# A change to a kernel

A Trainium2 kernel in raw Bass. Each change is traced through the code before it is run; then its result is given, and at the end why.

## The inputs

From the reference program:

~~~python
kernel_name = 'mk_conv_seq_d4_conv_nhwc384_r4_cfc780'
~~~

The reference program's inputs, by name, type and shape:

~~~text
x: float32 [16, 56, 56, 96]
L0_conv_mask_matrix: float32 [1024, 1, 49, 49]
L0_conv_norm1_scale: float32 [96]
L0_conv_norm1_bias: float32 [96]
L0_conv_qkv_w: float32 [96, 288]
L0_conv_qkv_b: float32 [288]
L0_conv_rel_bias_table: float32 [169, 12]
L0_conv_proj_w: float32 [96, 96]
L0_conv_proj_b: float32 [96]
L0_conv_norm2_scale: float32 [96]
L0_conv_norm2_bias: float32 [96]
L0_conv_mlp_w1: float32 [96, 384]
L0_conv_mlp_b1: float32 [384]
L0_conv_mlp_w2: float32 [384, 96]
L0_conv_mlp_b2: float32 [96]
L1_conv_norm1_w: float32 [96]
L1_conv_norm1_b: float32 [96]
L1_conv_qkv_w: float32 [96, 288]
L1_conv_qkv_b: float32 [288]
L1_conv_rel_bias_table: float32 [169, 12]
L1_conv_proj_w: float32 [96, 96]
L1_conv_proj_b: float32 [96]
L1_conv_norm2_w: float32 [96]
L1_conv_norm2_b: float32 [96]
L1_conv_mlp_w1: float32 [96, 384]
L1_conv_mlp_b1: float32 [384]
L1_conv_mlp_w2: float32 [384, 96]
L1_conv_mlp_b2: float32 [96]
L2_conv_norm1_w: float32 [96]
L2_conv_norm1_b: float32 [96]
L2_conv_qkv_w: float32 [288, 96]
L2_conv_qkv_b: float32 [288]
L2_conv_rel_bias_table: float32 [169, 12]
L2_conv_proj_w: float32 [96, 96]
L2_conv_proj_b: float32 [96]
L2_conv_norm2_w: float32 [96]
L2_conv_norm2_b: float32 [96]
L2_conv_fc1_w: float32 [384, 96]
L2_conv_fc1_b: float32 [384]
L2_conv_fc2_w: float32 [96, 384]
L2_conv_fc2_b: float32 [96]
L3_conv_ln1_g: float32 [96]
L3_conv_ln1_b: float32 [96]
L3_conv_qkv_w: float32 [96, 288]
L3_conv_qkv_b: float32 [288]
L3_conv_proj_w: float32 [96, 96]
L3_conv_proj_b: float32 [96]
L3_conv_rpb_table: float32 [169, 4]
L3_conv_ln2_g: float32 [96]
L3_conv_ln2_b: float32 [96]
L3_conv_fc1_w: float32 [96, 384]
L3_conv_fc1_b: float32 [384]
L3_conv_ln3_g: float32 [384]
L3_conv_ln3_b: float32 [384]
L3_conv_fc2_w: float32 [384, 96]
L3_conv_fc2_b: float32 [96]
~~~

## The kernel

This version passes the check below. Parts that the changes do not touch are left out, as marked.

~~~python
import numpy as np
import concourse.bass as bass
from concourse import mybir
from contextlib import ExitStack
F32 = mybir.dt.float32
ALU = mybir.AluOpType
ACT = mybir.ActivationFunctionType
AX = mybir.AxisListType
B, H, W, C = 16, 56, 56, 96
WS, SHIFT = 7, 3
N = WS * WS
NWR = H // WS
PAIRS_IMG = NWR * NWR // 2
ROW2 = 64
TOK = ROW2 + WS * WS
PAIR = 2 * N
IMGS = 4
GROUPS = B // IMGS
NP = IMGS * PAIRS_IMG
QUAD = 4
NQ = NP // QUAD
HID = 4 * C
HC = HID // 128
LAYERS = 4
EPS = 1e-5
HEADS = [12, 12, 12, 4]
KEYROW = 3 * N
# ... lines 28 to 31 left out
KEYS_A, KEYS_B = 2 * N + 25, 2 * N + 24
# ... lines 33 to 35 left out
P = 128
# ... lines 37 to 53 left out
    def __init__(self, index, count, offset=0, pairs=0, pair_count=None):
        self.base, self.count, self.offset = index, count, offset
        self.pairs, self.pair_count = pairs, pair_count
        self.static = isinstance(index, int)
# ... lines 58 to 61 left out
    def pair(self, d):
        return Unit(self.pairs, self.pair_count, self.offset * QUAD + d)
# ... lines 64 to 90 left out
def index_of_bias():
    at = np.stack(np.meshgrid(np.arange(WS), np.arange(WS), indexing="ij")).reshape(2, -1)
# ... lines 93 to 99 left out
    return np.roll(y.reshape(B, H, W, C), (SHIFT, SHIFT), axis=(1, 2))
def packed(inputs):
# ... lines 102 to 104 left out
    qkv, p, m1, m2, last, gains, bias = [], [], [], [], [], [], []
    for l in range(LAYERS):
# ... lines 107 to 122 left out
        rows = np.zeros((P, HEADS[l] * N), np.float32)
# ... lines 124 to 133 left out
def build(nc, d, x_in, out, vs):
    ctx = ExitStack()
    with ctx:
        def sb(name, shape):
            return ctx.enter_context(nc.sbuf_tensor(name, shape, F32))
        def sem(name):
            return ctx.enter_context(nc.semaphore(name))
# ... lines 141 to 143 left out
        rstd = sb("rstd", [PAIR, NP])
# ... lines 145 to 155 left out
        ident = sb("ident", [P, P])
        turn = sb("turn", [TOK, TOK])
# ... lines 158 to 167 left out
        bias = [sb(f"bias{l}", [P, 1 if l == 0 else 4, HEADS[l] * N]) for l in range(LAYERS)]
        xn = sb("xn", [PAIR, QUAD, C])
# ... lines 170 to 177 stand in the diff
        Vb = sb("Vb", [KEYS_B, 2, 2, 3, WIDE_B])
        Vl = sb("Vl", [PAIR, 2, 2, 2, 2 * QUAD * 25])
        rec = sb("rec", [TOK, QUAD * 12])
        Ot = sb("Ot", [TOK, QUAD, C])
# ... lines 182 to 184 left out
        G = sb("G", [P, 2, HC, QUAD * PAIR])
        mv3 = sb("mv3", [PAIR, QUAD, 2])
        sq3 = sb("sq3", [PAIR, QUAD])
# ... lines 188 to 195 stand in the diff
        shift3 = room[:, SHIFTS:SHIFTS + HC * P].rearrange("p (c q) -> p c q", c=HC)
        share3 = room[:, SHIFTS + HC * P:SHIFTS + (HC + 1) * P]
        Kfull = room[:, 0:2 * QUAD * PAIR].rearrange("p (s j n) -> p s j n", s=2, j=QUAD)
        mask4 = G[:, 0, 0, 0:4 * N].rearrange("p (a b) -> p a b", a=4)
        ps = ctx.enter_context(nc.psum_tensor("ps", [P, 8, 512], F32))
# ... lines 201 to 210 left out
        a_xn, a_t1, a_ht, a_v, a_vd, a_k, a_ke, a_q, a_qe = (sem(n) for n in (
            "xn_ready", "xnT_done", "hT_ready", "v_done", "v_dense_ready", "k_done", "k_ready", "q_done", "q_ready"))
        s_vw = sem("v_dense_written")
        s_vb = [sem("v_even_spread"), sem("v_odd_spread")]
        a_mb, a_sc, a_bi, a_mx, a_sub, a_exp, a_pt, a_pte = (sem(n) for n in (
            "bias_masked", "scores_done", "biased", "max_ready", "sub_ready", "exp_ready", "PT_done", "PT_ready"))
        a_pv, a_rec, a_o, a_ot, a_ote, a_y, a_res = (sem(n) for n in (
            "pv_done", "recip_ready", "o_ready", "OT_done", "OT_ready", "y_done", "residual_done"))
        s_mask = [sem("mask_even_loaded"), sem("mask_odd_loaded")]
        a_xc = sem("xn_centred")
# ... lines 221 to 223 left out
        (x_bn, x_agg, x_mv), (a_bn, a_agg, a_mv), (m_bn, m_agg, m_mv) = (
            [sem(f"{when}_{what}") for what in ("bn_stats_done", "bn_aggr_done", "mean_var_kept")]
# ... lines 226 to 235 left out
        m_xn, m_c2, m_t, m_h, m_w1, m_g, m_w2, m_res = (sem(n) for n in (
# ... lines 237 to 239 left out
            "ln3_squares_ready", "ln3_two_parts_added", "ln3_squares_added", "ln3_moments_kept",
            "ln3_mean_squared", "ln3_var_ready", "ln3_var_eps", "ln3_rstd"))
# ... lines 242 to 249 stand in the diff
        OTps = ps[0:C, Z_BANK, 0:QUAD * PAIR]
        Yps = ps[0:PAIR, Z_BANK, 0:QUAD * C]
        LAYER_WAITS = LAYERS * NP
        LAYER_QUADS = LAYERS * NQ
        RSTD_PHASES = 2 * LAYERS - 2
        def quad_steps(eng, base, body, full=4, first=0, last=NQ):
            skew, unroll = 2, 2
            pbase = base * QUAD if isinstance(base, int) else eng.snap(base * QUAD)
            for i in range(first - skew, first + full):
                body(Unit(0, base, i, 0, pbase), i, lambda d: first <= i + d < last)
            with eng.Fori(first + full, last - skew - unroll + 1, unroll) as r:
                n = eng.snap(base + r)
                r4 = eng.snap(r * QUAD)
                n4 = eng.snap(pbase + r4)
# ... lines 264 to 274 left out
        def rolled_steps(eng, base, body, last=NQ - 2):
# ... lines 276 to 305 left out
        def fill(eng, layer):
            base, attend, _, enter, norm, _ = layer(0, 0)
# ... lines 308 to 311 left out
        def all_layers(eng, layer, g):
            of_before = mlp_before = None
            for l in range(LAYERS):
                base, attend, mlp, enter, _, clear = layer(l, g)
# ... lines 316 to 339 left out
        def early(l, i):
            return i.static and i.index < 0
        def turned_at(l, i):
            bank = (4 if i.index == -1 else 0) if early(l, i) else X_BANK
            return ps[0:C, bank, 0:QUAD * PAIR]
# ... lines 345 to 350 left out
        def blocks_of(nh, par, w):
            if nh == 4:
                v = Vl[:, par, w, :, :].rearrange("p a (m j n) -> p a m j n", m=2, j=QUAD)
                return [(PAIR, PAIR * m, 2 * m, v[:, :, m]) for m in range(2)]
            va = Va[:, par, w, :, :].rearrange("p a (m j n) -> p a m j n", m=3, j=QUAD)
            vb = Vb[:, par, w, :, :].rearrange("p a (m j n) -> p a m j n", m=2, j=QUAD)
            out = []
            for m in range(2):
                out.append((KEYS_A, 5 * N * m, 5 * m, va[:, :, m]))
                out.append((KEYS_B, 5 * N * m + KEYS_A, 5 * m + 2, vb[:, :, m]))
            out.append((PAIR, 10 * N, 10, va[0:PAIR, 0:2, 2]))
            return out
# ... lines 363 to 369 left out
        def spread_count(l, g, i, t):
            return g * GROUP_READS + 16 * sum(READS[nh] for nh in HEADS[0:l]) * NQ // 2 + (
                i.index - t + 2) * (8 * READS[HEADS[l]])
        def stand(eng):
            eng.sem_inc(s_stand, 1)
        def waits(eng):
            def wait(s, p):
                if not (p.static and p.index < 0):
                    eng.wait_ge(s, p.done)
# ... lines 379 to 404 left out
        def _(sp):
# ... lines 406 to 415 left out
            for g in range(GROUPS):
                for l in range(LAYERS):
# ... lines 418 to 422 left out
                    def spread(i, j, on):
# ... lines 424 to 449 left out
                        if l == 0 and on(0):
                            masked = g * NP + i.index * QUAD + QUAD
                            sp.wait_ge(a_mb, masked if i.static else sp.snap(masked))
# ... lines 453 to 477 left out
        def _(pool):
# ... lines 479 to 482 left out
            def layer(l, g):
                xb = 0 if isinstance(g, int) else pool.snap((g % 2) * NP, min_val=0, max_val=NP)
                base = 0 if isinstance(g, int) else pool.snap(g * LAYER_QUADS + l * NQ)
# ... lines 486 to 496 left out
                def token_rstd(first, phase):
# ... lines 498 to 500 left out
                    pool.tensor_tensor(rstd[:, four], mv[:, four, 1], eps[:, :], ALU.add).then_inc(s_ve, 1)
                    pool.wait_ge(s_ve, count + 1)
                    stand(pool)
                    pool.tensor_tensor(rstd[:, four], rstd[:, four], neghalf[:, :], ALU.pow).then_inc(s_rstd, 1)
                    if l == LAYERS - 1:
                        minus = mean_count(first)
                        pool.tensor_tensor(nmr[:, four], mv[:, four, 0], negone[:, :], ALU.mult).then_inc(l_neg, 1)
                        pool.wait_ge(s_rstd, count + 1)
                        pool.wait_ge(l_neg, minus)
                        stand(pool)
                        pool.tensor_tensor(nmr[:, four], nmr[:, four], rstd[:, four], ALU.mult).then_inc(l_nmr, 1)
                wait = waits(pool)
                n = HEADS[l] * N
                def masked(quad, j, s):
                    if s == 0:
# ... lines 516 to 533 stand in the diff
                            pool.wait_ge(s_rstd, known if i.static else pool.snap(known))
                            if on(1):
                                wait(a_t1, i + 1)
# ... lines 537 to 547 stand in the diff
                            done = i - 3
                            wait(a_agg, done)
                            stand(pool)
                            pool.tensor_copy(mv[:, bass.ds(done.index * QUAD, QUAD), :],
                                             agg[:, (j + 1) % 2, :, :]).then_inc(a_mv, 1)
# ... lines 553 to 563 stand in the diff
                mwait = waits(pool)
                def mlp(i, j0, on):
# ... lines 566 to 570 left out
                    if on(1):
                        p = i + 1
                        mwait(m_xn, p)
                        v = x[:, bass.ds(xb + p.index * QUAD, QUAD), :]
                        b = c2[0:PAIR, l, :].unsqueeze(1).to_broadcast([PAIR, QUAD, C])
                        pool.tensor_tensor(v, v, b, ALU.add).then_inc(m_c2, 1)
# ... lines 577 to 579 left out
                    if l == LAYERS - 1 and on(0):
                        pool.wait_ge(l_sq, g * NQ + i.index + 1)
                        mwait(m_w2, i - 2)
                        pool.tensor_tensor(Gs[:, s, :], G2[:, 0, :], G2[:, 1, :], ALU.add).then_inc(l_half, 1)
                        pool.wait_ge(l_half, g * NQ + i.index + 1)
                        pool.tensor_tensor(Gs[:, s, :], Gs[:, s, :], G2[:, 2, :], ALU.add).then_inc(l_sum, 1)
# ... lines 586 to 598 left out
        def _(act):
# ... lines 600 to 608 left out
            load(act, bias[0][:, 0, :], d["bias0"])
            load(act, mask4[:, :, :].rearrange("p a b -> p (a b)"), d["mask4"])
            act.dma_start(room[:, 0:STAGED], d["bias"]).then_inc(s_braw, 16)
            act.wait_ge(s_const, n_const[0])
            act.wait_ge(s_memset, 2)
            def layer(l, g):
                xb = 0 if isinstance(g, int) else act.snap((g % 2) * NP, min_val=0, max_val=NP)
                base = 0 if isinstance(g, int) else act.snap(g * LAYER_QUADS + l * NQ)
                wait = waits(act)
                nh = HEADS[l]
                blocks = blocks_count(nh)
                def attend(i, j, on, slots=range(QUAD)):
                    o = (j + 1) % 2
                    def key_slot(a):
# ... lines 623 to 628 stand in the diff
                            act.wait_ge(s_nmr, g * 2 + (1 if i.static and i.index < 4 else 2))
                            if not i.static:
                                stand(act)
                            if on(1):
                                wait(a_t1, i + 1)
# ... lines 634 to 645 stand in the diff
                                key_slot(0)
# ... lines 647 to 661 stand in the diff
                                           ACT.Identity, bias=gb[:, l, 1:2],
                                           scale=gb[:, l, 0:1]).then_inc(a_ht, 1)
                        if s == 3 and on(-1):
# ... lines 665 to 676 stand in the diff
                    s = j0 % 2
                    if on(1):
# ... lines 679 to 681 left out
                        act.activation(h4[0:C, t, :, :].rearrange("p a b -> p (a b)"),
                                       ps[0:C, t, 0:QUAD * PAIR], ACT.Identity,
                                       bias=gb[:, l, 3:4], scale=gb[:, l, 2:3]).then_inc(m_h, 1)
                    if l == LAYERS - 1 and i.static and i.index == -2:
                        act.wait_ge(l_nmr, lbase + NQ // 2)
                        stand(act)
                    if l == LAYERS - 1 and i.static and i.index == 3:
                        act.wait_ge(l_nmr, lbase + NQ)
                        stand(act)
                    if l == LAYERS - 1 and on(2):
                        p = i + 2
                        mwait(m_t, i)
                        for j in range(QUAD):
                            pair = p.index * QUAD + j
                            at = bass.ds(pair, 1)
                            last = act.activation(xn4[:, s, j, :], x[:, xb + pair, :], ACT.Identity,
                                                  bias=nmr[:, at], scale=rstd[:, at])
                        last.then_inc(m_xn, 1)
                    if on(0):
                        mwait(m_w1, i)
                        mwait(m_w2, i - 2)
                        func = ACT.Gelu_apprx_tanh if l == 0 else ACT.Gelu
                        act.activation(G[:, s, :, :], ps[:, 2:2 + HC, 0:QUAD * PAIR], func).then_inc(m_g, 1)
                        if l == LAYERS - 1:
# ... lines 706 to 708 left out
                            act.activation(G2, G[:, s, :, :], ACT.Square).then_inc(l_sq, 1)
# ... lines 710 to 716 left out
        def _(pe):
# ... lines 718 to 727 left out
            def layer(l, g):
                base = 0 if isinstance(g, int) else pe.snap(g * LAYER_QUADS + l * NQ)
                wait = waits(pe)
                nh = HEADS[l]
                blocks = blocks_count(nh)
                Ops = outputs_of(nh)
                def busy(bank, times, wide=512):
                    for _ in range(times):
                        pe.matmul(ps[:, bank, 512 - wide:512], ident[:, :], w2[:, :, :, :].rearrange("p l c n -> p (l c n)")[:, 0:wide], start=True, stop=True)
# ... lines 737 to 745 left out
                def attend(i, j, on, slots=range(QUAD)):
                    t, o = j % 2, (j + 1) % 2
                    def project(dst, which):
                        at = slice(qkv_at(l, which), qkv_at(l, which + 1))
                        return pe.matmul(dst[0:at.stop - at.start, :], wqkv[:, at],
                                         hT[:, :, :, :].rearrange("p j w n -> p (j w n)"), start=True, stop=True)
                    def weigh(par, pairs):
                        pieces = [blocks_of(nh, par, w) for w in range(2)]
                        for p in pairs:
                            for b in range(blocks):
                                for w in range(2):
                                    rows, _, h, v = pieces[w][b]
                                    v = v[:, :, p]
                                    out = Ops[ROW2 * w:ROW2 * w + N, p, h:h + v.shape[1], :]
# ... lines 760 to 810 stand in the diff
                            if l == 0 and s in (0, 2):
                                average_of(g, 1, 0, s // 2)
                        if s == 0 and on(1):
                            wait(a_ht, i + 1)
                            if i.static and i.index == 0:
                                pe.wait_ge(s_ones, g * LAYERS + l + 1)
# ... lines 817 to 828 stand in the diff
                                pe.wait_ge(m_res, base - 1)
                            for p in range(QUAD):
# ... lines 831 to 836 stand in the diff
                            wait(a_o, i - 1)
                            if on(1):
                                wait(a_vd, i + 1)
# ... lines 840 to 856 stand in the diff
                    mwait(m_g, p)
                    mwait(m_res, p - 2)
                    if p.static and p.index == 0:
                        pe.wait_ge(a_res, base + NQ)
                    wide = C if l < LAYERS - 1 else C + 2
                    for j in range(QUAD):
                        for c in range(HC):
                            weights = w2[:, l, c, :] if l < LAYERS - 1 else w3[:, c, :]
                            last = pe.matmul(ps[0:PAIR, 6 + t, wide * j:wide * j + weights.shape[1]],
                                             G[:, t, c, PAIR * j:PAIR * (j + 1)], weights,
                                             start=(c == 0), stop=(c == HC - 1))
                    if l == LAYERS - 1:
                        pe.wait_ge(l_sum, lbase + p.index + 1)
                        for j in range(QUAD):
                            last = pe.matmul(ps[0:PAIR, 6 + t, wide * j + C + 1:wide * (j + 1)],
                                             Gs[:, t, PAIR * j:PAIR * (j + 1)], w3[:, 0, C:C + 1],
                                             start=True, stop=True)
                    last.then_inc(m_w2, 1)
# ... lines 875 to 907 left out
        def _(dve):
            def stats(u, half, at, n, t, bn):
                stand(dve)
                for j in range(n):
                    last = dve.bn_stats(bst[:, t, j, :], x[:, half + (at + j), :])
                last.then_inc(bn, 1)
            def aggregate(u, n, t, bn, ag):
                dve.wait_ge(bn, u.done)
                stand(dve)
                for j in range(n):
                    last = dve.bn_aggr(agg[:, t, j, :], bst[:, t, j, :])
                last.then_inc(ag, 1)
            def keep(u, at, n, t, ag, kept):
                dve.wait_ge(ag, u.done)
                dve.tensor_copy(mv[:, bass.ds(at, n), :], agg[:, t, 0:n, :]).then_inc(kept, 1)
# ... lines 923 to 955 left out
            for l in range(1, LAYERS):
                nh = HEADS[l]
                for v in range(4):
                    last = dve.tensor_tensor(bias[l][:, v, :].rearrange("p (h k) -> p h k", k=N),
# ... lines 960 to 963 left out
            def layer(l, g):
# ... lines 965 to 974 left out
                def image_views(part):
# ... lines 976 to 978 left out
                    pairs = slice(of.start * PAIRS_IMG, of.stop * PAIRS_IMG)
                    imb = imean[:, of].unsqueeze(2).to_broadcast([PAIR, of.stop - of.start, PAIRS_IMG])
                    return of, means, dev, pairs, imb
                def image_sums(group, k, part):
                    of, means, _, _, _ = image_views(part)
# ... lines 984 to 989 left out
                    dve.reduce_sum(isum[:, of], means, axis=AX.X).then_inc(s_avg, 1)
                def image_squares(group, k, part):
                    of, means, dev, pairs, imb = image_views(part)
                    at, ch = norm_index(group, k, part) * 4, norm_index(group, k, part) * 6
                    dve.wait_ge(s_avg, at + 2)
                    stand(dve)
                    dve.tensor_copy(imean[:, of], ps[0:PAIR, norm_bank(k, part), of]).then_inc(s_chain, 1)
                    dve.wait_ge(s_chain, ch + 1)
                    stand(dve)
                    dve.tensor_tensor(dev, means, imb, ALU.subtract).then_inc(s_chain, 1)
                    dve.wait_ge(s_chain, ch + 2)
                    stand(dve)
                    dve.tensor_tensor(vpe[:, pairs], vpe[:, pairs], vpe[:, pairs], ALU.mult).then_inc(s_chain, 1)
                    dve.wait_ge(s_chain, ch + 3)
                    stand(dve)
                    dve.tensor_tensor(vpe[:, pairs], vpe[:, pairs], mv[:, pairs, 1], ALU.add).then_inc(s_chain, 1)
                    dve.wait_ge(s_chain, ch + 4)
                    stand(dve)
                    dve.reduce_sum(isum[:, of], dev, axis=AX.X).then_inc(s_avg, 1)
                def image_var(group, k, part):
                    of, means, _, _, imb = image_views(part)
                    dve.wait_ge(s_avg, norm_index(group, k, part) * 4 + 4)
                    stand(dve)
                    dve.tensor_scalar(ivar[:, of], ps[0:PAIR, norm_bank(k, part), of], EPS, None,
                                      ALU.add).then_inc(s_nm, 1)
                    dve.tensor_copy(means, imb).then_inc(s_chain, 1)
                def image_scale(group, k, part):
                    of, _, dev, pairs, _ = image_views(part)
# ... lines 1018 to 1023 left out
                    if k == 0:
                        dve.scalar_tensor_tensor(nmr[:, pairs], mv[:, pairs, 0], -1.0, vpe[:, pairs], ALU.mult,
                                                 ALU.mult).then_inc(s_nmr, 1)
# ... lines 1027 to 1045 left out
                def clear():
                    dve.memset(ps[:, O_BANK, :], 1.0).then_inc(s_ones, 1)
                    dve.wait_ge(s_ones, g * LAYERS + l + 1)
                    stand(dve)
                def attend(i, j, on, slots=range(QUAD)):
                    t, o = j % 2, (j + 1) % 2
                    dense = Vd[:, 0:QUAD * (C + nh)].rearrange("p (h j n) -> p h j n", j=QUAD, n=dh + 1)[:, :, :, 0:dh]
                    if l > 0 and on(0):
# ... lines 1054 to 1089 stand in the diff
                            dve.reciprocal(rec[:, 0:QUAD * nh], outs[:, :, dh]).then_inc(a_rec, 1)
                            wait(a_rec, i - 1)
                            dve.tensor_tensor(
# ... lines 1093 to 1098 stand in the diff
                                written = (g * LAYER_QUADS + l * NQ + i.index + 1) * 16
# ... lines 1100 to 1113 stand in the diff
                next_count = NQ if known_group else dve.snap((g + 1) * NQ)
                def mlp(i, j0, on):
                    s = j0 % 2
                    o = (s + 1) % 2
                    if l == 0 and i.static:
# ... lines 1119 to 1122 left out
                        if i.index == 2:
                            image_squares(g, 1, 1)
# ... lines 1125 to 1152 left out
                    if last_layer and on(-2):
# ... lines 1154 to 1156 left out
                        for j in range(QUAD):
                            v = x[:, xb + p.index * QUAD + j, :]
                            at = (C + 2) * j
                            last = dve.scalar_tensor_tensor(v, ps[0:PAIR, 6 + s, at:at + C], r3[:, s, j:j + 1], v,
                                                            ALU.mult, ALU.add)
                        last.then_inc(m_res, 1)
                    if last_layer and on(-1):
# ... lines 1164 to 1167 left out
                        mwait(m_w2, p)
                        dve.tensor_copy(mv3[:, :, :], sums[:, :, C:C + 2]).then_inc(l_mv, 1)
                        dve.wait_ge(l_mv, known)
                        dve.tensor_tensor(sq3[:, :], mv3[:, :, 0], mv3[:, :, 0], ALU.mult).then_inc(l_m2, 1)
                        dve.wait_ge(l_m2, known)
                        dve.tensor_tensor(var3[:, :], mv3[:, :, 1], sq3[:, :], ALU.subtract).then_inc(l_var, 1)
                        dve.wait_ge(l_var, known)
                        dve.tensor_scalar(vp3[:, o, :], var3[:, :], 0.0, EPS, ALU.max, ALU.add).then_inc(l_vp, 1)
                    if not last_layer and on(-1):
                        p = i - 1
                        mwait(m_w2, p)
# ... lines 1179 to 1224 left out
~~~

## The check

Each version is built for the chip and then run in the instruction-level simulator with its race detector on. The run must end, and the outputs must be finite and agree with the reference within bounds. A version can fail by a data race, a semaphore race, a deadlock, NaN or inf, wrong values, a read of memory that it has not written, or a refusal by the build. The simulator fills memory that was never written with NaN and refuses most reads of bytes that still belong to an earlier tile.

## Change 1, to the kernel above

~~~diff
--- before.py
+++ after.py
@@ -170,8 +170,8 @@
         hT = sb("hT", [C + 1, QUAD, 2, N])
         QT = sb("QT", [P, 2, QUAD, PAIR])
         room = sb("room", [P, ROOM])
-        S = sb("S", [TOK, 2, 12 * N])
-        mx = sb("mx", [TOK, 2, 12])
+        S = sb("S", [TOK, QUAD, 12 * N])
+        mx = sb("mx", [TOK, QUAD, 12])
         PT = sb("PT", [KEYS_A, 4, 5, PAIR])
         Vd = sb("Vd", [PAIR, QUAD * 12 * 9])
         Va = sb("Va", [KEYS_A, 2, 2, 3, WIDE_A])
@@ -188,8 +188,8 @@
         var3 = sb("var3", [PAIR, QUAD])
         vp3 = sb("vp3", [PAIR, 2, QUAD])
         r3 = sb("r3", [PAIR, 2, QUAD])
-        masked_bias = G[0:TOK, :, :, :].rearrange("p a b c -> p (a b c)")[:, 0:24 * N].rearrange(
-            "p (s h n) -> p s h n", s=2, h=12)
+        masked_bias = G[0:TOK, :, :, :].rearrange("p a b c -> p (a b c)")[:, 0:QUAD * 12 * N].rearrange(
+            "p (s h n) -> p s h n", s=QUAD, h=12)
         Kbd = room[:, 0:2 * QUAD * 2 * KEYROW].rearrange("p (s j w a n) -> p s j w a n", s=2, j=QUAD, w=2, a=3)
         G2 = room[:, SQUARES:SQUARES + HC * QUAD * PAIR].rearrange("p (c q) -> p c q", c=HC)
         Gs = QT[:, :, :, :].rearrange("p s j q -> p s (j q)")
@@ -242,8 +242,9 @@
         s_w3 = sem("ln3_weights_scaled")
         s_w3ps = sem("ln3_weight_sums_done")
         block = ctx.enter_context(nc.Block())
-        Sps = ps[0:TOK, 0:4, 0:KEYROW]
-        Sps4 = ps[0:TOK, 0:4, 0:N]
+        def scores_of(nh, s):
+            wide = KEYROW if nh == 12 else N
+            return ps[0:TOK, 0:4, wide * (s % 2):wide * (s % 2 + 1)]
         PT_BANK = 4
         O_BANK, Z_BANK, X_BANK = 5, 6, 7
         Vps = ps[0:PAIR, Z_BANK, 0:4 * C]
@@ -516,18 +517,23 @@
                         loaded = (g * NQ + quad.index - j % 2 + 2) * 16
                         pool.wait_ge(s_mask[j % 2], loaded if quad.static else pool.snap(loaded))
                     masks_of = mask0[:, j % 2, s, :].unsqueeze(1).to_broadcast([TOK, 12, N])
-                    pool.tensor_tensor(masked_bias[:, s % 2, :, :],
+                    pool.tensor_tensor(masked_bias[:, s, :, :],
                                        bias[0][0:TOK, 0, :].rearrange("p (h k) -> p h k", k=N), masks_of,
                                        ALU.add).then_inc(a_mb, 1)
                 def attend(i, j, on, slots=range(QUAD)):
+                    def below(p):
+                        wait(a_mx, i.pair(p))
+                        v = S[:, p, 0:n].rearrange("p (h k) -> p h k", k=N)
+                        m = mx[:, p, 0:HEADS[l]].unsqueeze(2).to_broadcast([TOK, HEADS[l], N])
+                        pool.tensor_tensor(v, v, m, ALU.subtract).then_inc(a_sub, 1)
                     for s in slots:
-                        if l == 0 and s < 3 and on(0):
-                            masked(i, j, s + 1)
-                        if l == 0 and s == 3 and on(1):
-                            if early(l, i) and not isinstance(g, int):
-                                pool.wait_ge(m_w2, base - 1)
-                            masked(i + 1, j + 1, 0)
-                        if s == 0 and l > 0 and on(2):
+                        if s == 0 and on(0):
+                            below(0)
+                            if l == 0:
+                                wait(a_bi, i.pair(-1))
+                                masked(i, j, 3)
+                            below(1)
+                        if s == 1 and l > 0 and on(2):
                             ahead = i + 2
                             four = bass.ds(ahead.index * QUAD, QUAD)
                             known = (g * RSTD_PHASES + 2 * l - 2) * NQ + ahead.index + 1
@@ -537,11 +543,24 @@
                             pool.tensor_tensor(xn[:, :, :], x[:, bass.ds(xb + ahead.index * QUAD, QUAD), :],
                                                mv[:, four, 0:1].to_broadcast([PAIR, QUAD, C]),
                                                ALU.subtract).then_inc(a_xc, 1)
-                        if on(0):
-                            wait(a_mx, i.pair(s))
-                            v = S[:, s % 2, 0:n].rearrange("p (h k) -> p h k", k=N)
-                            m = mx[:, s % 2, 0:HEADS[l]].unsqueeze(2).to_broadcast([TOK, HEADS[l], N])
-                            pool.tensor_tensor(v, v, m, ALU.subtract).then_inc(a_sub, 1)
+                            wait(a_xc, i + 2)
+                            pool.tensor_tensor(xn[:, :, :], xn[:, :, :],
+                                               rstd[:, bass.ds((i + 2).index * QUAD, QUAD)].unsqueeze(2)
+                                               .to_broadcast([PAIR, QUAD, C]), ALU.mult).then_inc(a_xn, 1)
+                        if l == 0 and s == 2 and on(1):
+                            if early(l, i) and not isinstance(g, int):
+                                pool.wait_ge(m_w2, base - 1)
+                            wait(a_bi, i.pair(1))
+                            masked(i + 1, j + 1, 0)
+                            masked(i + 1, j + 1, 1)
+                        if s == 3 and on(0):
+                            below(2)
+                            below(3)
+                        if l == 0 and s == 3 and on(1):
+                            if early(l, i) and not isinstance(g, int):
+                                pool.wait_ge(m_w2, base)
+                            wait(a_bi, i.pair(2))
+                            masked(i + 1, j + 1, 2)
                         if l == 0 and s == 3 and i.static and i.index == NQ - 1:
                             image_rstd(g, 1, 0)
                         if s == 2 and on(-3):
@@ -553,11 +572,6 @@
                             if l > 0:
                                 wait(a_mv, done)
                                 token_rstd(Unit(done.index * QUAD, None), 2 * l - 1)
-                        if s == 0 and l > 0 and on(2):
-                            wait(a_xc, i + 2)
-                            pool.tensor_tensor(xn[:, :, :], xn[:, :, :],
-                                               rstd[:, bass.ds((i + 2).index * QUAD, QUAD)].unsqueeze(2)
-                                               .to_broadcast([PAIR, QUAD, C]), ALU.mult).then_inc(a_xn, 1)
                 def enter():
                     if l == 0:
                         pool.sem_inc(a_xc, NQ)
@@ -623,6 +637,14 @@
                         return act.activation(
                             Kbd[:, o, :, :, a, :].rearrange("p j w n -> p (j w) n"),
                             keys_at(l, i).rearrange("p (g n) -> p g n", n=N), ACT.Copy, scale=kmask[:, a:a + 1])
+                    def rise(quad, p):
+                        wait(a_sub, quad.pair(p))
+                        act.activation(S[:, p, 0:nh * N], S[:, p, 0:nh * N], ACT.Exp).then_inc(a_exp, 1)
+                    def turned(quad, p):
+                        rows = KEYS_A if nh == 12 else PAIR
+                        wait(a_pt, quad.pair(p))
+                        act.activation(PT[0:rows, p, 0:blocks, :].rearrange("p b q -> p (b q)"),
+                                       ps[0:rows, PT_BANK, 0:blocks * PAIR], ACT.Copy).then_inc(a_pte, 1)
                     for s in slots:
                         if l == 0 and s == 0 and on(2):
                             ahead = i + 2
@@ -634,12 +656,10 @@
                             at = bass.ds(ahead.index * QUAD, 1)
                             act.activation(xn[:, :, :], x[:, bass.ds(xb + ahead.index * QUAD, QUAD), :],
                                            ACT.Identity, bias=nmr[:, at], scale=vpe[:, at]).then_inc(a_xn, 1)
-                        e = (s + 1) % 2
-                        prior = i.pair(s - 1)
-                        has_prior = on(-1) if s == 0 else on(0)
-                        if has_prior:
-                            wait(a_sub, prior)
-                            act.activation(S[:, e, 0:nh * N], S[:, e, 0:nh * N], ACT.Exp).then_inc(a_exp, 1)
+                        if s == 0 and on(-1):
+                            rise(i - 1, 2)
+                            rise(i - 1, 3)
+                            turned(i - 1, 2)
                         if s == 0 and on(1):
                             wait(a_k, i + 1)
                             if nh == 12:
@@ -647,15 +667,23 @@
                             else:
                                 act.activation(Kfull[:, o, :, :].rearrange("p j n -> p (j n)"), keys_at(l, i),
                                                ACT.Copy).then_inc(a_ke, 1)
-                        if s == 1 and nh == 12 and on(1):
-                            key_slot(1)
+                        if s == 1 and on(-1):
+                            turned(i - 1, 3)
+                        if s == 1 and on(0):
+                            rise(i, 0)
                         if s == 1 and on(1):
                             wait(a_q, i + 1)
                             act.activation(QT[:, o, :, :].rearrange("p j n -> p (j n)"),
                                            queries_at(l, i), ACT.Copy,
                                            scale=float(C // nh) ** -0.5).then_inc(a_qe, 1)
+                        if s == 2 and on(0):
+                            rise(i, 1)
+                            turned(i, 0)
                         if s == 2 and nh == 12 and on(1):
+                            key_slot(1)
                             key_slot(2).then_inc(a_ke, 1)
+                        if s == 3 and on(0):
+                            turned(i, 1)
                         if s == 3 and on(2):
                             wait(a_t1, i + 2)
                             act.activation(hT[0:C, :, :, :].rearrange("p j w n -> p (j w n)"), turned_at(l, i),
@@ -665,12 +693,6 @@
                             wait(a_ot, i - 1)
                             act.activation(OT[0:C, :, :].rearrange("p j n -> p (j n)"), OTps,
                                            ACT.Copy).then_inc(a_ote, 1)
-                        if has_prior:
-                            rows = KEYS_A if nh == 12 else PAIR
-                            wait(a_pt, prior)
-                            act.activation(
-                                PT[0:rows, (s + 3) % 4, 0:blocks, :].rearrange("p b q -> p (b q)"),
-                                ps[0:rows, PT_BANK, 0:blocks * PAIR], ACT.Copy).then_inc(a_pte, 1)
                 mwait = waits(act)
                 lbase = g * NQ
                 def mlp(i, j0, on):
@@ -760,51 +782,49 @@
                                     last = pe.matmul(out, PT[0:rows, p, b, N * w:N * (w + 1)], v,
                                                      start=(nh == 4 or b % 2 == 0), stop=True, skip_group_check=True)
                         return last
-                    for s in slots:
-                        e = (s + 1) % 2
-                        prior, before = i.pair(s - 1), i.pair(s - 2)
-                        if isinstance(g, int):
-                            busy(2, 2 if s in (0, 3) else 1)
-                        if i.static and i.index == 0 and s == 1:
-                            busy(4, 3)
-                        if on(0):
-                            if s == 0:
-                                wait(a_ke, i)
-                                wait(a_qe, i)
-                            wait(a_bi, prior)
+                    def score(pairs):
+                        for s in pairs:
+                            out = scores_of(nh, s)
                             for k in range(4):
                                 rows = slice(GRP * k, GRP * (k + 1))
                                 for w in range(2):
                                     q = QT[rows, t, s, 0:ROW2] if w == 0 else QT[rows, t, s, N:PAIR]
                                     to = slice(0, ROW2) if w == 0 else slice(ROW2, TOK)
                                     if nh == 12:
-                                        keys, out = Kbd[rows, t, s, w, :, :].rearrange("p a n -> p (a n)"), Sps[to, k, :]
+                                        keys = Kbd[rows, t, s, w, :, :].rearrange("p a n -> p (a n)")
                                     else:
-                                        keys, out = Kfull[rows, t, s, N * w:N * (w + 1)], Sps4[to, k, :]
-                                    last = pe.matmul(out, q, keys, start=True, stop=True)
+                                        keys = Kfull[rows, t, s, N * w:N * (w + 1)]
+                                    last = pe.matmul(out[to, k, :], q, keys, start=True, stop=True)
                             last.then_inc(a_sc, 1)
-                        if s == 3 and on(2):
-                            if early(l, i) and i.index == -1:
-                                busy(4, 1)
-                            wait(a_xn, i + 2)
-                            if on(1) and not early(l, i):
-                                wait(a_ke, i + 1)
-                            for p in range(QUAD):
-                                last = pe.transpose(turned_at(l, i)[:, PAIR * p:PAIR * (p + 1)], xn[:, p, :],
-                                                    ident[0:PAIR, 0:PAIR])
-                            last.then_inc(a_t1, 1)
-                        if s == 3 and on(0):
-                            wait(a_pte, i.pair(1))
-                            wait(a_o, i - 1)
-                            spread = spread_count(l, g, i, t)
-                            pe.wait_ge(s_vb[t], spread if i.static else pe.snap(spread))
-                            weigh(t, (0, 1))
+                    def turn_pair(quad, p):
+                        wait(a_pte, quad.pair(p - 1))
+                        if i.static and i.index == 0 and p > 0:
+                            busy(4, 1)
+                        if i.static and on(-1) and not on(1):
+                            busy(4, 1, 256)
+                        wait(a_exp, quad.pair(p))
+                        for b, (rows, at, _, _) in enumerate(blocks_of(nh, 0, 0)):
+                            last = pe.transpose(ps[0:rows, PT_BANK, PAIR * b:PAIR * b + TOK],
+                                                S[:, p, at:at + rows], turn[:, :])
+                        last.then_inc(a_pt, 1)
+                    for s in slots:
+                        if isinstance(g, int):
+                            busy(2, 2 if s in (0, 3) else 1)
+                        if i.static and i.index == 0 and s == 1:
+                            busy(4, 3)
+                        if s == 0 and on(0):
+                            wait(a_ke, i)
+                            wait(a_qe, i)
+                            wait(a_bi, i.pair(-1))
+                            score((0, 1))
                         if s == 0 and on(-2):
                             wait(a_ote, i - 2)
                             for p in range(QUAD):
                                 last = pe.matmul(Yps[:, C * p:C * (p + 1)], OT[:, p, :], wp[:, l, :],
                                                  start=True, stop=True)
                             last.then_inc(a_y, 1)
+                        if s == 0 and on(-1):
+                            turn_pair(i - 1, 2)
                         if i.static and on(0) and not on(1):
                             if l > 0 or s == 0:
                                 busy(X_BANK, 1, 392)
@@ -817,12 +837,16 @@
                                 if l > 0:
                                     pe.wait_ge(m_res, base)
                             project(keys_at(l, i), 1).then_inc(a_k, 1)
+                        if s == 0 and on(-1):
+                            turn_pair(i - 1, 3)
                         if s == 1 and on(1):
                             wait(a_res, i - 2)
                             project(queries_at(l, i), 0).then_inc(a_q, 1)
                         if s == 1 and on(-1):
                             wait(a_pte, (i - 1).pair(3))
                             weigh(o, (2, 3)).then_inc(a_pv, 1)
+                        if s == 1 and on(0):
+                            turn_pair(i, 0)
                         if s == 2 and on(1):
                             wait(a_qe, i + 1)
                             if early(l, i) and not isinstance(g, int):
@@ -831,6 +855,20 @@
                                 last = pe.matmul(Vps[:, C * p:C * (p + 1)], hT[:, p, :, :].rearrange("p w n -> p (w n)"),
                                                  wqkv[:, qkv_at(l, 2):qkv_at(l, 2) + C], start=True, stop=True)
                             last.then_inc(a_v, 1)
+                        if s == 2 and on(0):
+                            wait(a_bi, i.pair(1))
+                            score((2, 3))
+                            turn_pair(i, 1)
+                        if s == 3 and on(2):
+                            if early(l, i) and i.index == -1:
+                                busy(4, 1)
+                            wait(a_xn, i + 2)
+                            if on(1) and not early(l, i):
+                                wait(a_ke, i + 1)
+                            for p in range(QUAD):
+                                last = pe.transpose(turned_at(l, i)[:, PAIR * p:PAIR * (p + 1)], xn[:, p, :],
+                                                    ident[0:PAIR, 0:PAIR])
+                            last.then_inc(a_t1, 1)
                         if s == 3 and on(-1):
                             if i.static and not on(0):
                                 busy(1, 1)
@@ -840,17 +878,12 @@
                             for p in range(QUAD):
                                 last = pe.transpose(ps[0:C, Z_BANK, PAIR * p:PAIR * p + TOK], Ot[:, p, :], turn[:, :])
                             last.then_inc(a_ot, 1)
-                        if on(-1) if s == 0 else on(0):
-                            wait(a_pte, before)
-                            if i.static and i.index == 0 and s > 1:
-                                busy(4, 1)
-                            if i.static and on(-1) and not on(1):
-                                busy(4, 1, 256)
-                            wait(a_exp, prior)
-                            for b, (rows, at, _, _) in enumerate(blocks_of(nh, 0, 0)):
-                                last = pe.transpose(ps[0:rows, PT_BANK, PAIR * b:PAIR * b + TOK],
-                                                    S[:, e, at:at + rows], turn[:, :])
-                            last.then_inc(a_pt, 1)
+                        if s == 3 and on(0):
+                            wait(a_pte, i.pair(1))
+                            wait(a_o, i - 1)
+                            spread = spread_count(l, g, i, t)
+                            pe.wait_ge(s_vb[t], spread if i.static else pe.snap(spread))
+                            weigh(t, (0, 1))
                 mwait = waits(pe)
                 lbase = g * NQ
                 def second(p, t):
@@ -1054,36 +1087,43 @@
                         low = 2 * ((i.index % NWR + 1) // NWR)
                         if not i.static:
                             low = dve.snap(low, min_val=0, max_val=2)
+                    def bias_and_max(s):
+                        u = i.pair(s)
+                        if l == 0:
+                            b = masked_bias[:, s, :, :].rearrange("p h k -> p (h k)")
+                            dve.wait_ge(a_mb, g * NP + u.index + 1)
+                            if not i.static:
+                                stand(dve)
+                        else:
+                            b = bias[l][0:TOK, bass.ds(low, 2), :][:, s // 3, :]
+                        dst = S[:, s, 0:n].rearrange("p (g n) -> p g n", g=4)
+                        wait(a_sc, u)
+                        dve.tensor_tensor(dst, scores_of(nh, s), b.rearrange("p (g n) -> p g n", g=4),
+                                          ALU.add).then_inc(a_bi, 1)
+                        wait(a_bi, u)
+                        dve.reduce_max(mx[:, s, 0:nh], S[:, s, 0:n].rearrange("p (h k) -> p h k", k=N),
+                                       axis=AX.X).then_inc(a_mx, 1)
                     for s in slots:
-                        e = s % 2
                         if l == 0 and i.static and i.index == NQ - 1:
                             if s == 0:
                                 image_sums(g, 1, 0)
                             if s == 3:
                                 image_var(g, 1, 0)
-                        if on(0):
-                            u = i.pair(s)
-                            if l == 0:
-                                b = masked_bias[:, e, :, :].rearrange("p h k -> p (h k)")
-                                dve.wait_ge(a_mb, g * NP + u.index + 1)
-                                if not i.static:
-                                    stand(dve)
-                            else:
-                                b = bias[l][0:TOK, bass.ds(low, 2), :][:, s // 3, :]
-                            dst = S[:, e, 0:n]
-                            scores = Sps if nh == 12 else Sps4
-                            b, dst = (b.rearrange("p (g n) -> p g n", g=4),
-                                      dst.rearrange("p (g n) -> p g n", g=4))
-                            wait(a_sc, u)
-                            dve.tensor_tensor(dst, scores, b, ALU.add).then_inc(a_bi, 1)
-                            wait(a_bi, u)
-                            dve.reduce_max(mx[:, e, 0:nh], S[:, e, 0:n].rearrange("p (h k) -> p h k", k=N),
-                                           axis=AX.X).then_inc(a_mx, 1)
+                        if s == 0 and on(0):
+                            bias_and_max(0)
                         if s == 0 and on(-2):
                             wait(a_y, i - 2)
                             v = x[:, bass.ds(xb + (i - 2).index * QUAD, QUAD), :]
                             dve.tensor_tensor(v, Yps.rearrange("p (a c) -> p a c", c=C), v,
                                               ALU.add).then_inc(a_res, 1)
+                        if s == 0 and on(0):
+                            bias_and_max(1)
+                        if s == 1 and on(-2):
+                            wait(a_res, i - 2)
+                            if not (i.static and i.index < 4):
+                                wait(a_mv, i - 4)
+                            stats(i - 2, xb, (i - 2).index * QUAD, QUAD, t, a_bn)
+                            aggregate(i - 2, QUAD, t, a_bn, a_agg)
                         if s == 1 and on(-1):
                             wait(a_pv, i - 1)
                             outs = Ops.rearrange("p j h n -> p (j h) n")
@@ -1093,6 +1133,8 @@
                                 Ot[:, :, :].rearrange("p j (h n) -> p (j h) n", n=dh), outs[:, :, 0:dh],
                                 rec[:, 0:QUAD * nh].unsqueeze(2).to_broadcast([TOK, QUAD * nh, dh]),
                                 ALU.mult).then_inc(a_o, 1)
+                        if l == 0 and i.static and i.index == NQ - 1 and s == 1:
+                            image_squares(g, 1, 0)
                         if s == 2 and on(1):
                             wait(a_v, i + 1)
                             if on(0):
@@ -1100,14 +1142,10 @@
                                 dve.wait_ge(s_vw, written if i.static else dve.snap(written))
                             made = Vps.rearrange("p (j h n) -> p h j n", j=QUAD, n=dh)
                             dve.tensor_copy(dense, made).then_inc(a_vd, 1)
-                        if s == 3 and on(-2):
-                            wait(a_res, i - 2)
-                            if not (i.static and i.index < 4):
-                                wait(a_mv, i - 4)
-                            stats(i - 2, xb, (i - 2).index * QUAD, QUAD, t, a_bn)
-                            aggregate(i - 2, QUAD, t, a_bn, a_agg)
-                        if l == 0 and i.static and i.index == NQ - 1 and s == 1:
-                            image_squares(g, 1, 0)
+                        if s == 2 and on(0):
+                            bias_and_max(2)
+                        if s == 3 and on(0):
+                            bias_and_max(3)
                 mwait = waits(dve)
                 lbase = 0 if known_group else dve.snap(g * NQ)
                 last_layer = l == LAYERS - 1
~~~

### Trace

1. Hunks in order.
 - `S`, `mx`: second dim 2 to QUAD.
 - `masked_bias`: four slots of 588 floats over `G`.
 - `scores_of(nh, s)`: replaces `Sps`/`Sps4`; banks 0 to 3, columns `wide*(s%2)` onward.
 - Pool: `masked` writes slot s; `below(p)` does the subtraction; slots reordered; new `a_bi` and `m_w2` waits; the `xn` product moves beside its centring.
 - ACT: `rise`, `turned` replace the `prior` blocks; `key_slot(1)` moves to slot 2.
 - PE: `score((0, 1))` in slot 0, `score((2, 3))` in slot 2; `turn_pair` placed by name; transposes and `weigh` reordered.
 - DVE: `bias_and_max(s)`; stats move from slot 3 to slot 1; `image_squares` stays in slot 1.

2. Sizes. NWR = 8, PAIRS_IMG = 32, NP = 128, NQ = 32. `G` holds 2*3*392 = 2352 floats per partition, and `masked_bias` needs 4*12*49 = 2352, an exact fit. `S` grows by 2*588*4 = 4704 bytes per partition and `mx` by 96. The whole SBUF total cannot be formed from the printed lines. Scores reach column 294 for twelve heads and 98 for four, inside one 512-column bank.

3. Does the wider `masked_bias` meet the previous group's `G`? Slots 0 and 1 fill columns 0 to 1175, which is `G[:, 0]`; slots 2 and 3 fill `G[:, 1]`. Quad 30 uses parity 0 and quad 31 parity 1. Slots 0 and 1 follow `pool.wait_ge(m_w2, base - 1)`, covering quad 30. Slot 2 follows `pool.wait_ge(m_w2, base)`, covering quad 31; slot 3 comes later on Pool. Bytes are safe. Whether the stronger wait can block Pool before its own MLP work for quad 31 depends on the left-out `all_layers` lines; nothing printed shows a cycle.

4. `a_mb` order. At i = -1: slots 0, 1, then 2; at i = 0, slot 0: slot 3, count 4. Middle quad i = 10: pair 43 at its slot 0, pairs 44 and 45 at its slot 2, pair 46 at its slot 3. Counts rise in pair order, as `dve.wait_ge(a_mb, g * NP + u.index + 1)` needs. Reuse of each mask slot is closed by `wait(a_bi, i.pair(-1))`, `i.pair(1)` and `i.pair(2)`.

5. Reuse of `S[p]`. The DVE write for quad i pair 0 waits `a_sc`; PE issued `turn_pair(i-1, 0)` well before, and the Trainium skill's TensorE page states that matmuls complete in program order. Pair 2: `turn_pair(i-1, 2)` in slot 0 precedes `score((2, 3))` in slot 2. Pairs 1 and 3 follow likewise. `mx[p]` is read by `below`, whose `a_sub` leads to `a_exp` and that transpose. Closed.

6. `PT` and bank 4. `turn_pair` waits `a_pte` of the pair before it. `turned` produces 2, 3, 0, 1 around the quad boundary, the same order as PE. `PT[0]` for quad i is rewritten after `turn_pair(i, 0)`, which follows the earlier `weigh(t, (0, 1))`. `weigh(o, (2, 3))` precedes `turn_pair(i, 2)`. Closed.

7. Deadlock, middle quad i. PE: scores 0, 1; Y(i-2); turn(i-1, 2); K(i+1); turn(i-1, 3); Q(i+1); weigh(i-1); turn(i, 0); V(i+1); scores 2, 3; turn(i, 1); transposes; weigh(i).
 ACT: in layer 0 first xn(i+2); rise(i-1, 2) and (i-1, 3), turned(i-1, 2), first key part, turned(i-1, 3), rise(i, 0), QT, rise(i, 1), turned(i, 0), the other keys, turned(i, 1), hT, OT(i-1).
 DVE: pair 0, residual(i-2), pair 1, stats, output, dense V, pairs 2 and 3.
 V needs `a_qe(i+1)`, which follows rise(i, 0) and Pool's `below(0)`; pair 0 is already scored. Scores 2, 3 need `a_bi` of pair 1, which needs only Y(i-2) ahead on DVE. turn(i, 1) needs rise(i, 1), fed by `below(1)`. No cycle appears in printed lines. At i = NQ the `on(-1)` parts finish pairs 2 and 3.

8. Stats moved. The waits on `a_res(i-2)` and `a_mv(i-4)` travel with them. Pool copies quad i-4 at its quad i-1, slot 2, and that needs `a_agg(i-4)` from DVE quad i-2. Slot `t = j % 2` is free by then. Closed.

9. Score PSUM bytes. Pair 0 and pair 2 share columns 0:147; pair 1 and pair 3 share 147:294. `wait(a_bi, i.pair(-1))` covers the earlier pairs 2 and 3; `wait(a_bi, i.pair(1))` covers 0 and 1. No byte is overwritten before its read.

10. Are the banks also exclusive? `score((0, 1))` runs `for s in pairs`, and `last.then_inc(a_sc, 1)` sits inside that loop. At i = 0 PE writes pair 0 into banks 0 to 3, columns 0:147, increments `a_sc` to 1 (relative), and goes straight on to pair 1 in the same banks 0 to 3, columns 147:294. No wait lies between.
 DVE meanwhile passes `wait(a_sc, u)` at count 1 and runs `dve.tensor_tensor(dst, scores_of(nh, s), ...)`, reading partitions 0:113 of banks 0 to 3. PE writes partitions 0:64 and 64:113 of those banks, so the quadrants coincide.

11. Can something order them? DVE's read of pair 0 needs only pair 0's count; PE's pair 1 writes need nothing from DVE. The removed code had `wait(a_bi, prior)` before every pair's scores; now it stands once per two. The Trainium skill's PSUM page says two engines on one bank and quadrant at once raise `PSUM_COLLISION` even at disjoint columns, and that the hardware does not arbitrate. The suspicion stands. The same holds for pairs 2 and 3, in every quad and layer; with four heads the columns are 0:49 and 49:98, still one bank.

12. Other banks. Z_BANK is handed over by `a_res`, `a_qe`, `a_vd`, `a_ote`; X_BANK by `a_ke` and `a_ht`; O_BANK by `a_o` and `a_pv`. `busy(1, 1)` with `not on(0)` comes after `turn_pair(NQ-1, 3)`, whose `a_exp` implies the last score read. `busy(2, ...)` needs an integer g; where such a g reaches `attend` is left out. Only the score banks newly share two engines.

13. Weighing. Slot reuse, counts and bytes close. The unordered pair is the PE write of pair 1 against the DVE read of pair 0 in banks 0 to 3, met in the first quad of layer 0, with nothing in the order to prevent it. The remaining doubt is whether the detector judges PSUM by bank or by byte; by byte the columns are disjoint. The forecast is a PSUM bank conflict reported as a data race.

Verdict before the run: it fails with a data race (chance of passing: 35 in 100).

### Result

The version failed with a data race.

~~~text
PsumBankConflict: PSUM bank conflict (core 0): DVE READ(ps) and the earlier PE WRITE(ps) both use PSUM bank 0, partitions 0-31, and nothing orders them: the earlier instruction is PE instruction #52 and engine DVE is only synchronized with PE instructions through #51.
Prior Instruction I-11174 :  PE Matmult out=[dt.float32@ps_set+147:[[4096, 64], [1, 147]]] in=[dt.float32@room_set+294:[[2744, 32], [1, 147]], dt.float32@QT_set+98:[[784, 32], [1, 64]]] start_tensor_calc=True stop_tensor_calc=True tile_size=(32, 64) tile_position=(0, 0) 
Current Instruction I-20626 : DVE TensorTensor wait:S[scores_done]>=R[DVE_tmp_20623] out=[dt.float32@S_set:[[2352, 113], [1, 588]]] in=[dt.float32@ps_set:[[4096, 113], [512, 4], [1, 147]], dt.float32@G_set:[[2352, 113], [1, 588]]] op=AluOpType.add  update:S[biased]++1
~~~

## Trying a fix

Steps 10 and 11 found it: PE instruction #52 is the pair 1 matmul at `ps_set+147`, while DVE is synchronized only through #51, the end of pair 0. Waiting in DVE for the second pair's `a_sc` orders both and keeps paired scoring.

~~~diff
--- before.py
+++ after.py
@@ -1098,5 +1098,5 @@
                             b = bias[l][0:TOK, bass.ds(low, 2), :][:, s // 3, :]
                         dst = S[:, s, 0:n].rearrange("p (g n) -> p g n", g=4)
-                        wait(a_sc, u)
+                        wait(a_sc, i.pair(s // 2 * 2 + 1))
                         dve.tensor_tensor(dst, scores_of(nh, s), b.rearrange("p (g n) -> p g n", g=4),
                                           ALU.add).then_inc(a_bi, 1)
~~~

Pairs 0 and 1 are now both written before DVE reads either, and the same holds for 2 and 3; the existing `a_bi` waits hold PE off until both are read. PE has no wait inside `score`, so the later wait adds no cycle, and no count or space changes. The main risk is a fault hidden so far, above all the Pool wait `pool.wait_ge(m_w2, base)` against the left-out interleaving of the previous group's last quad. Chance of passing: 72 in 100.

The patched version failed with a data race.

~~~text
PsumBankConflict: PSUM bank conflict (core 0): DVE READ(ps) and the earlier PE WRITE(ps) both use PSUM bank 6, partitions 0-31, and nothing orders them: the earlier instruction is PE instruction #4209 and engine DVE is only synchronized with PE instructions through #4183. Two engines may not access one 2048-byte PSUM bank within the same 32-partition quadrant at the same time, reads included and whether or not their bytes overlap (here partitions 0-127 on PE and 0-97 on DVE): the bank is one single-ported RAM per partition and the hardware does not arbitrate. On trn2 the NEFF runs to completion and NRT reports TRAINIUM_NC_ERROR_TYPE_PSUM_COLLISION (NRT_EXEC_COMPLETED_WITH_ERR, code 1004), a colliding read can return corrupted data and a colliding Activation or DVE write is mostly dropped; measured for every pairing of a PE write, an Activation read or write and a DVE read or write in one block, clean across quadrants and across banks. Order the two with a semaphore wait, or put them on different banks. (neuron-cc's scheduler fences such pairs, in a pass concourse does not run; Tile s
~~~

### A second try, on top of the first

The first fault is gone; another shows, in bank 6. PE #4209 writes partitions 0-127; DVE reads 0-97. Counted from #4183 as the last V matmul of i = -1 come one `busy`, four transposes, 16 scores, K and `busy(4, 3)`: 25, then the Q projection of quad 1, #4209. It likely writes Z_BANK; DVE's read is likely the `Vps` copy of quad 0, and the numbers place it in an early quad of layer 1. The old `wait(a_bi, prior)` at slot 1 also covered that copy, being later on DVE. The change removed it, `wait(a_res, i - 2)` is void at i = 0 and 1, and the `a_vd` wait before the OT transposes starts only at i = 1, slot 3. Q must wait for `a_vd` of quad i, which also closes i = 1.

~~~diff
--- before.py
+++ after.py
@@ -841,4 +841,5 @@
                             turn_pair(i - 1, 3)
                         if s == 1 and on(1):
+                            wait(a_vd, i)
                             wait(a_res, i - 2)
                             project(queries_at(l, i), 0).then_inc(a_q, 1)
~~~

DVE raises `a_vd` for quad i in its step i - 1, ahead of anything that needs Q(i + 1), so the wait adds no cycle; in middle quads the OT transposes of step i - 1 already waited for it. V(i + 1) follows Q and is covered too. Counts and space stay. Remaining risks are a further order that the removed `a_bi` waits carried at a layer boundary, and Pool's `m_w2` wait in later groups. Chance of passing: 70 in 100.

The patched version passed the check.

The check passes, so both orders hold up together; the patched version was not run on a chip. The run does not prove the bank of `queries_at`, a left-out line, nor test the `a_vd` line without the first repair. The patch cures both faults. It gives up overlap between DVE's read of a half's first pair and PE's scoring of the second. In middle quads `wait(a_vd, i)` repeats an order that the OT transposes already supply. The second try's remark that it also closes i = 1 is wrong, since nothing was open there: before `score((0, 1))` at i = 1, `wait(a_bi, i.pair(-1))` waits for pair 3 of quad 0, which DVE handles after the `Vps` copy of quad 1. Only the projection at i = 0 lacked an order.

## Why change 1 failed

Two rules decide the case. By the first message and the Trainium skill's PSUM page, two engines on one bank and quadrant need an order even where their columns are disjoint. Before the change, `wait(a_bi, prior)` ahead of each pair's scores supplied it.

The second fault follows from how `waits` works: it skips a static negative index, so a wait on quad `i - 2` orders nothing in the first two quads, and a bank handed over by it needs another wait there. The per-pair `a_bi` waits had supplied that order too, because DVE runs its steps in program order.

A chip would be exposed too: the page measured `PSUM_COLLISION`, with mostly wrong data in the colliding reads, where a stream of TensorE writes overlapped VectorE reads on one bank and quadrant. This kernel was not run on one.

The trace in hindsight. The forecast was right. Steps 10 and 11 decided it, and the result settles step 13's doubt: the checker judges by bank.

Step 12 closed too much with "Z_BANK is handed over by `a_res`" and "Only the score banks newly share two engines". The run of the first try showed a second conflict, in bank 6, which the first one had hidden. Step 13, which names a single unordered pair, is incomplete for the same reason. With `wait(a_vd, i)` before the query projection, the patched version passed. `queries_at` is left out, so its bank is inferred from the instruction count and the runs.

Step 7's freedom from cycles and step 3's MLP order rested partly on left-out lines. The patched version ran to its end under the check, so neither blocked there.

To carry over. When PSUM writes are batched so that one wait covers several pieces in one bank and quadrant, check that the reader of the first piece on another engine is ordered against every later write of the batch, by a wait on either side, and recheck waits that the helper skips at negative first-trip indices.
